# A change to a kernel

A Trainium2 kernel in raw Bass. Each change is traced through the code before it is run; then its result is given, and at the end why.

## The inputs

From the reference program:

~~~python
kernel_name = 'mk_xattn_ffn_d2_seqx_r8_f819a9'
~~~

The reference program's inputs, by name, type and shape:

~~~text
x: float32 [16, 128, 128]
ctx_1024: float32 [16, 77, 128]
fside_Bx16xSxS2_0: float32 [16, 16, 128, 77]
mask_Bx16xSxS2_bk0: bool [16, 16, 128, 77]
L0_xattn_Wq: float32 [1024, 128]
L0_xattn_Wk: float32 [1024, 128]
L0_xattn_Wv: float32 [1024, 128]
L0_xattn_Wo: float32 [128, 1024]
L0_xattn_bo: float32 [128]
L0_ffn_wqkv: float32 [2, 128, 1536]
L0_ffn_q_scale: float32 [2, 64]
L0_ffn_k_scale: float32 [2, 64]
L0_ffn_wo: float32 [2, 512, 128]
L0_ffn_ln_g: float32 [2, 128]
L0_ffn_ln_b: float32 [2, 128]
L0_ffn_w1: float32 [2, 128, 682]
L0_ffn_b1: float32 [2, 682]
L0_ffn_w2: float32 [2, 341, 128]
L0_ffn_b2: float32 [2, 128]
L1_xattn_Wq: float32 [128, 128]
L1_xattn_bq: float32 [128]
L1_xattn_Wk: float32 [128, 128]
L1_xattn_bk: float32 [128]
L1_xattn_Wv: float32 [128, 128]
L1_xattn_bv: float32 [128]
L1_xattn_Wo: float32 [128, 128]
L1_xattn_bo: float32 [128]
L1_ffn_clip_x: float32 [1]
L1_ffn_clip_down: float32 [1]
L1_ffn_w_gate: float32 [352, 128]
L1_ffn_w_up: float32 [352, 128]
L1_ffn_w_down: float32 [128, 352]
~~~

## The kernel

This version passes the check below. Parts that the changes do not touch are left out, as marked.

~~~python
from contextlib import ExitStack
import concourse.bass as bass
from concourse import mybir
ALU = mybir.AluOpType
ACT = mybir.ActivationFunctionType
AX = mybir.AxisListType
F32 = mybir.dt.float32
BF16 = mybir.dt.bfloat16
U8 = mybir.dt.uint8
MASKED = -1.0e30
LN_EPS = 1e-5
WINDOW = 64
# ... lines 13 to 15 left out
def need(eng, sem, value):
    if not isinstance(value, int) or value > 0:
        eng.wait_ge(sem, value)
# ... lines 19 to 26 left out
class Core:
    def __init__(self, nc, ctx, B, T, D, M):
        self.nc, self.sems, self.kept = nc, [], []
        self.B, self.T, self.D, self.M = B, T, D, M
# ... lines 31 to 36 left out
        self.half = self.sb(ctx, "half", [128, 32])
# ... lines 38 to 40 left out
        self.bank = [ctx.enter_context(nc.psum_tensor(f"bank{i}", [128, 512], F32)) for i in range(8)]
    def sb(self, ctx, name, shape, dt=F32):
        return ctx.enter_context(self.nc.sbuf_tensor(name, shape, dt))
    def sem(self, name):
        self.sems.append(self.nc.alloc_semaphore(name=name))
        return self.sems[-1]
# ... lines 47 to 58 left out
        self.core, self.ctx, self.name = core, ctx, name
# ... lines 60 to 71 left out
        D, T, DH = core.D, core.T, dram["cos"].shape[2]
# ... lines 73 to 87 left out
class FfnWeights(Weights):
    def __init__(self, core, ctx, dram, layer):
        super().__init__(core, ctx, f"c{layer}")
        D, T = core.D, core.T
# ... lines 92 to 94 left out
        self.sizes = [min(self.W, self.HID - c * self.W) for c in range(self.CH)]
# ... lines 96 to 101 left out
    def load(self, sp, dram):
# ... lines 103 to 107 left out
        for c, n in enumerate(self.sizes):
# ... lines 109 to 115 left out
        D = core.D
# ... lines 117 to 123 left out
class QuantisedWeights(Weights):
    QMAX = 127.0
    ROUND = 1.5 * 2.0 ** 23
    def __init__(self, core, ctx, dram):
        super().__init__(core, ctx, "e")
        D, I = core.D, dram["w_gate"].shape[0]
        self.CH = CH = -(-I // 128)
        self.sizes = [min(128, I - 128 * c) for c in range(CH)]
# ... lines 132 to 141 left out
    def fill(self, pool):
        for i in range(2):
            self.core.nc.gpsimd.memset(self.wgu[self.sizes[-1]:128, i, self.CH - 1, :], 1.0).then_inc(self.filled, 1)
            pool.wait_ge(self.filled, i + 1)
    def load(self, sp, dram):
# ... lines 147 to 149 left out
        for i, w in enumerate(("w_gate", "w_up")):
            for c, n in enumerate(self.sizes):
# ... lines 152 to 156 left out
    def quantise(self, dve, part):
        nc, CH, D = self.core.nc, self.CH, self.core.D
        rows = self.wgu[:, :, :, :].rearrange("i w c d -> i (w c) d")
        wd = self.wd[:, :]
        if part == 0:
# ... lines 162 to 164 left out
        if part == 1:
            nc.vector.tensor_reduce(self.top[:, 2 * CH:], wd, AX.X, ALU.max, apply_absolute_value=True).then_inc(self.steps, 1)
            dve.wait_ge(self.steps, 2)
            nc.vector.tensor_scalar(self.scale[:, :], self.top[:, :], 1.0 / self.QMAX, None, ALU.mult).then_inc(self.steps, 1)
            dve.wait_ge(self.steps, 3)
            nc.vector.reciprocal(self.inv[:, :], self.scale[:, :]).then_inc(self.steps, 1)
            nc.vector.tensor_scalar(self.diag[:, :], self.core.eye[:, :], self.scale[:, 2 * CH:], None,
                                    ALU.mult).then_inc(self.steps, 1)
        if part == 2:
            dve.wait_ge(self.steps, 5)
            nc.vector.tensor_tensor(rows, rows, self.inv[:, 0:2 * CH].unsqueeze(2).to_broadcast([128, 2 * CH, D]),
                                    ALU.mult).then_inc(self.steps, 1)
        if part == 3:
            nc.vector.tensor_scalar(wd, wd, self.inv[:, 2 * CH:], None, ALU.mult).then_inc(self.steps, 1)
        if part >= 4:
            op0, a, op1, b = ((ALU.max, -self.QMAX - 1.0, ALU.min, self.QMAX),
                              (ALU.add, self.ROUND, ALU.subtract, self.ROUND))[part // 2 - 2]
            tile = (rows, wd)[part % 2]
            dve.wait_ge(self.steps, part + 2)
# ... lines 184 to 193 left out
def cross_attention_0(core, dram, later):
    nc, B, T, D, M = core.nc, core.B, core.T, core.D, core.M
# ... lines 196 to 202 left out
    pj, ps, pt, po = core.bank[0:2], core.bank[2:4], core.bank[4:6], core.bank[6:8]
# ... lines 204 to 206 left out
    def sem(name):
        return core.sem("a_" + name)
# ... lines 209 to 254 left out
    out_full, x_made = sem("out_full"), sem("x_made")
# ... lines 256 to 258 left out
    KT1 = slice(G * M, G * M + M)
    ROW = slice(512 - D, 512)
    def heads(g):
        return slice(G * g, G * g + G)
# ... lines 263 to 268 left out
    with nc.Block() as block:
# ... lines 270 to 304 left out
        def _(pool):
            nc.gpsimd.memset(core.half[:, :], -0.5).then_inc(filled, 1)
# ... lines 307 to 311 left out
            def body(k, par, hk):
                for g in range(NG):
                    b, gg = next_group(k, g)
                    if has(b, B):
                        pool.wait_ge(p_inverse, b * NG + (gg + 1))
                        nc.gpsimd.tensor_tensor(p[:, gg, :, :], p[:, gg, :, :],
                                                rec[:, gg, :].unsqueeze(2).to_broadcast([T, G, M]),
                                                ALU.mult).then_inc(p_normed, 1)
                    b, gg, _, _ = ahead(k, par, hk, g)
                    if has(b, B):
                        pool.wait_ge(s_topped, b * NG + (gg + 1))
                        nc.gpsimd.tensor_tensor(p[:, gg, :, :], p[:, gg, :, :],
                                                top[:, gg, :].unsqueeze(2).to_broadcast([T, G, M]),
                                                ALU.subtract).then_inc(s_shifted, 1)
                    if g == 1 and has(k - 2, B):
                        pool.wait_ge(x_var, k - 1)
                        nc.gpsimd.tensor_tensor(rs1[:, :], ve1[:, :], core.half[:, 0:1], ALU.pow).then_inc(x_root, 1)
                    if isinstance(k, int) and k == 0:
                        four = slice(4 * g, 4 * g + 4)
                        pool.wait_ge(normed, B)
                        pool.wait_ge(wo_loaded, 32)
                        nc.gpsimd.tensor_tensor(x[:, four, :], x[:, four, :], bo[:, :].unsqueeze(1).to_broadcast([T, 4, D]),
                                                ALU.add).then_inc(bo_added, 1)
            sweep(pool, body, **STEPS)
        @block.scalar
        def _(act):
# ... lines 338 to 340 left out
            def body(k, par, hk):
                n, other = k + 1, 1 - par
                for g in range(NG):
# ... lines 344 to 347 left out
                    for i in range(2):
                        four = slice(4 * i, 4 * i + 4)
# ... lines 350 to 353 left out
                        if g == 1 and has(n, B):
                            act.wait_ge(k_full, n * 2 + (i + 1))
                            for r in range(2):
                                rows = slice(DK * r, DK * r + DK)
# ... lines 358 to 379 left out
        def _(dve):
# ... lines 381 to 383 left out
            def body(k, par, hk):
                n, other = k + 1, 1 - par
                for g in range(NG):
# ... lines 387 to 404 left out
                    if g == 1 and has(n, B):
                        dve.wait_ge(k1_full, n + 1)
                        nc.vector.tensor_scalar(core.kT1[:, n, :], ps[1][:, KT1], bk1[:, 0:1], None, ALU.add).then_inc(k1_out, 1)
                    if g == 2 and has(n, B):
                        dve.wait_ge(v1_full, n + 1)
                        nc.vector.tensor_tensor(core.v1[:, n, :], ps[0][0:M, ROW], bv1[:, :], ALU.add)
                    if g == 3 and isinstance(k, int) and k == 1:
                        dve.wait_ge(bo_added, B // 4)
                    if g == 3 and has(k - 1, B):
                        dve.wait_ge(out_full, k)
                        nc.vector.tensor_tensor(x[:, k - 1, :], x[:, k - 1, :], ps[1][:, ROW], ALU.add).then_inc(x_made, 1)
                    if has(b, B):
                        dve.wait_ge(unit_loaded[bp], hb * 48 + 48)
                        need(dve, p_turned, b * NG + (gg + 1 - NG))
                        nc.vector.tensor_tensor(p[:, gg, :, :], ps[gg % 2][:, 0:G * M].rearrange("t (h m) -> t h m", m=M),
                                                gate[:, bp, heads(gg), :], ALU.mult).then_inc(s_gated, 1)
                    b1, g1 = next_group(k, g)
                    if has(b1, B):
                        dve.wait_ge(p_made, b1 * NG + (g1 + 1))
                        nc.vector.tensor_reduce(total[:, g1, :], p[:, g1, :, :], AX.X, ALU.add).then_inc(p_summed, 1)
                    if g == 1 and has(k - 2, B):
                        dve.wait_ge(x_mean, k - 1)
                        nc.vector.tensor_scalar(ve1[:, :], mv1[:, 1:2], LN_EPS, None, ALU.add).then_inc(x_var, 1)
                    if has(b, B):
                        dve.wait_ge(s_gated, b * NG + (gg + 1))
                        nc.vector.scalar_tensor_tensor(p[:, gg, :, :], mask[:, bp, heads(gg), :], MASKED, p[:, gg, :, :],
                                                       ALU.mult, ALU.add).then_inc(s_masked, 1)
# ... lines 432 to 434 left out
                    if g == 2 and has(k - 2, B):
                        dve.wait_ge(x_root, k - 1)
                        nc.vector.tensor_scalar(y[:, k - 2, :], x[:, k - 2, :], mv1[:, 0:1], rs1[:, 0:1],
                                                ALU.subtract, ALU.mult).then_inc(y_made, 1)
# ... lines 439 to 446 left out
        def _(pe):
# ... lines 448 to 469 left out
            def body(k, par, hk):
                n, other = k + 1, 1 - par
                for g in range(NG):
# ... lines 473 to 489 left out
                    if g == 3 and has(k - 1, B):
# ... lines 491 to 495 left out
                        m.then_inc(out_full, 1)
# ... lines 497 to 531 left out
def norm_stream(core, name, y_into_x=False, arrived=None):
    nc, B, D = core.nc, core.B, core.D
# ... lines 534 to 537 left out
    def join(engine, i):
        four = slice(4 * i, 4 * i + 4)
        engine.tensor_tensor(x[:, four, :], x[:, four, :], y[:, four, :], ALU.add).then_inc(added, 1)
    def on_vector(dve, i):
        if i < FOURS:
# ... lines 543 to 556 left out
            nc.vector.tensor_scalar(mv[:, 4 * i:4 * i + 4, 1], mv[:, 4 * i:4 * i + 4, 1], LN_EPS, None,
                                    ALU.add).then_inc(varied, 1)
        if i:
            dve.wait_ge(rooted, i)
            for b in range(4 * i - 4, 4 * i):
                nc.vector.tensor_scalar(y[:, b, :], x[:, b, :], mv[:, b, 0:1], rs[:, b:b + 1],
                                        ALU.subtract, ALU.mult).then_inc(normed, 1)
    def on_pool(pool, i):
# ... lines 565 to 568 left out
        nc.gpsimd.tensor_tensor(rs[:, 4 * i:4 * i + 4], mv[:, 4 * i:4 * i + 4, 1], core.half[:, 0:4],
                                ALU.pow).then_inc(rooted, 1)
    return on_vector, on_pool, normed
def turn_stream(core, name, src, shifted, banks, made=None):
    nc, B, T, D = core.nc, core.B, core.T, core.D
    hT = core.hT
    turned, out = core.sem(name + "_turned"), core.sem(name + "_out")
    lo, hi = slice(0, D // 2), slice(D // 2, D)
# ... lines 577 to 585 left out
    def on_scalar(act, i):
        act.wait_ge(turned, i + 1)
        bank = banks[i][:, :].rearrange("d (b t) -> d b t", t=T)
        if shifted:
            nc.scalar.activation(hT[lo, 4 * i:4 * i + 4, :], bank[lo, :, :], ACT.Copy)
            nc.scalar.activation(hT[hi, 4 * i:4 * i + 4, 1:T], bank[hi, :, 0:T - 1], ACT.Copy).then_inc(out, 1)
        else:
            nc.scalar.activation(hT[:, 4 * i:4 * i + 4, :], bank, ACT.Copy).then_inc(out, 1)
    return on_tensor, on_scalar, out
def local_attention(core, weights, layer):
    nc, B, T, D = core.nc, core.B, core.T, core.D
# ... lines 597 to 603 left out
    b_oT, b_v, b_o, b_q, b_k, b_p = (core.bank[i] for i in (0, 1, 2, 3, 4, 7))
    b_s = core.bank[5:7]
# ... lines 606 to 608 left out
    def sem(name):
        return core.sem(f"b{layer}_{name}")
# ... lines 611 to 646 left out
    out_full, y_made = sem("out_full"), sem("y_made")
    STEPS = dict(first=-1, last=B + 1, steady=3, pairs=(B - 6) // 2)
    with nc.Block() as block:
        @block.gpsimd
        def _(pool):
# ... lines 652 to 656 left out
            def body(k, par, hk):
# ... lines 658 to 660 left out
                for i in range(2):
                    pool.wait_ge(qk_out, n * 2 + (i + 1))
                    need(pool, both_made, k * 2 + (i + 1))
                    for r in range(2):
                        at, of = slice(32 * r, 32 * r + 32), slice(32 - 32 * r, 64 - 32 * r)
                        m = nc.gpsimd.tensor_tensor(tmp[:, i, :, at], raw[:, other, i, :, of],
                                                    tb[:, i, at].unsqueeze(1).to_broadcast([T, H, 32]), ALU.mult)
                    m.then_inc(sin_made, 1)
                pool.wait_ge(bounded, n + 1)
                nc.gpsimd.tensor_tensor(ri[:, other, :, :], ss[:, other, :, :],
                                        core.half[:, 0:2 * H].rearrange("t (i h) -> t i h", i=2),
                                        ALU.pow).then_inc(rooted, 1)
                for i in range(2):
                    pool.wait_ge(both_made, n * 2 + (i + 1))
                    pool.wait_ge(rooted, n + 1)
                    nc.gpsimd.tensor_tensor(rot[:, other, i, :, :], rot[:, other, i, :, :],
                                            ri[:, other, i, :].unsqueeze(2).to_broadcast([T, H, DH]),
                                            ALU.mult).then_inc(rot_made, 1)
            sweep(pool, body, **STEPS)
        @block.scalar
        def _(act):
            act.wait_ge(filled, 3)
            turn_act(act, 0)
            def body(k, par, hk):
# ... lines 685 to 688 left out
                def raw_out(i):
                    bank, full = ((b_q, q_full), (b_k, k_full))[i]
# ... lines 691 to 693 left out
                    nc.scalar.activation(raw[:, other, i, :, :].rearrange("t h d -> t (h d)"), bank[:, :],
# ... lines 695 to 716 left out
                if has(k, B):
# ... lines 718 to 720 left out
                    for r in range(2):
                        rows = slice(64 * r, 64 * r + 64)
# ... lines 723 to 731 left out
        def _(dve):
            def stage(n, place):
                need(dve, v_full, n - 1)
                nc.vector.tensor_scalar(hs[:, place, :], hT[:, n, :], 1.0, None, ALU.mult).then_inc(h_staged, 1)
# ... lines 736 to 738 left out
            nc.vector.tensor_tensor(ta[:, :, :], cos[:, :, :], gain[:, :, :], ALU.mult).then_inc(tables, 1)
            for r in range(2):
                at, of = slice(32 * r, 32 * r + 32), slice(32 - 32 * r, 64 - 32 * r)
                nc.vector.tensor_tensor(tb[:, :, at], sin[:, :, at], gain[:, :, of], ALU.mult).then_inc(tables, 1)
# ... lines 743 to 746 left out
            def body(k, par, hk):
                n, other = k + 1, 1 - par
                def shifted(u, g):
# ... lines 750 to 754 left out
                    nc.vector.tensor_tensor(p[:, g, :, :], s, top[:, g, :].unsqueeze(2).to_broadcast([T, G, T]),
                                            ALU.subtract).then_inc(s_shifted, 1)
                def outputs(g):
# ... lines 758 to 763 left out
                    nc.vector.tensor_tensor(o[:, other, g * G:g * G + G, :], src[:, :, 0:DH],
                                            rec[:, g, :].unsqueeze(2).to_broadcast([T, G, DH]),
                                            ALU.mult).then_inc(o_out, 1)
                if has(k - 1, B):
                    shifted(k - 1, 1)
                if has(n, B):
                    for i in range(2):
                        dve.wait_ge(qk_out, n * 2 + (i + 1))
                        need(dve, q_turned if i == 0 else k_turned, k)
                        nc.vector.tensor_tensor(rot[:, other, i, :, :], raw[:, other, i, :, :],
                                                ta[:, i, :].unsqueeze(1).to_broadcast([T, H, DH]),
                                                ALU.mult).then_inc(cos_made, 1)
# ... lines 776 to 782 left out
                if has(n, B):
                    dve.wait_ge(squared, n + 1)
                    need(dve, rooted, n - 1)
                    nc.vector.tensor_reduce(ss[:, other, :, :], sq[:, :, :, :], AX.X, ALU.add).then_inc(summed, 1)
# ... lines 787 to 790 left out
                if has(n, B):
                    for i in range(2):
                        dve.wait_ge(cos_made, n * 2 + (i + 1))
                        dve.wait_ge(sin_made, n * 2 + (i + 1))
                        nc.vector.tensor_tensor(rot[:, other, i, :, :], rot[:, other, i, :, :], tmp[:, i, :, :],
                                                ALU.add).then_inc(both_made, 1)
                if has(k - 2, B):
                    dve.wait_ge(out_full, k - 1)
                    nc.vector.tensor_tensor(y[:, k - 2, :], y[:, k - 2, :], b_oT[:, 0:D], ALU.add).then_inc(y_made, 1)
# ... lines 800 to 805 left out
        def _(pe):
# ... lines 807 to 809 left out
            def body(k, par, hk):
                n, other = k + 1, 1 - par
                def project(i):
                    bank, out, was, full = ((b_q, qT_out, n - 1, q_full), (b_k, kz_out, k * 2, k_full),
                                            (b_v, v_out, n, v_full))[i]
                    need(pe, out, was)
                    nc.tensor.matmul(bank[:, :], hs[:, other, :], w[:, i * F:i * F + F]).then_inc(full, 1)
# ... lines 817 to 877 left out
                if has(k - 2, B):
# ... lines 879 to 881 left out
                    m.then_inc(out_full, 1)
# ... lines 883 to 889 left out
def local_ffn(core, weights, layer):
    nc, T, D = core.nc, core.T, core.D
# ... lines 892 to 894 left out
    HID, CH, W, sizes = weights.HID, weights.CH, weights.W, weights.sizes
# ... lines 896 to 898 left out
    b_sh, b_hT, b_g, b_a, b_out = core.bank[0], core.bank[1], core.bank[2:4], core.bank[4:6], core.bank[6]
# ... lines 900 to 902 left out
    def sem(name):
        return core.sem(f"c{layer}_{name}")
# ... lines 905 to 916 left out
    out_full, out_added, y_made = sem("out_full"), sem("out_added"), sem("y_made")
    STEPS = dict(first=-1, last=U + 1, steady=2, pairs=(U - 4) // 2)
    def chunk(bank, c):
        return bank[c // 2][0:sizes[c], c % 2 * N:c % 2 * N + N]
    with nc.Block() as block:
        @block.gpsimd
        def _(pool):
            def body(k, par, hk):
                n = k + 1
                if has(n, U):
                    pool.wait_ge(varied, n + 1)
                    nc.gpsimd.tensor_tensor(rs[:, :], mv[:, :, 1], core.half[:, 0:J], ALU.pow).then_inc(rooted, 1)
            sweep(pool, body, **STEPS)
        @block.scalar
        def _(act):
            weights.wait(act)
            def body(k, par, hk):
# ... lines 934 to 939 left out
                if has(k, U):
                    for c in range(CH):
# ... lines 942 to 944 left out
                        nc.scalar.activation(gl[0:sizes[c], c, :], chunk(b_g, c), ACT.Gelu,
                                             bias=b1g[0:sizes[c], c:c + 1]).then_inc(g_out, 1)
# ... lines 947 to 952 left out
        def _(dve):
            weights.wait(dve)
            def body(k, par, hk):
                n, other = k + 1, 1 - par
                if has(n, U):
                    need(dve, turned, k)
                    nc.vector.tensor_scalar(s[:, other, :, 0:D // 2], y[:, bass.ds(n * J, J), 0:D // 2], 1.0, None,
                                            ALU.mult).then_inc(low_made, 1)
# ... lines 961 to 972 left out
                    nc.vector.tensor_scalar(mv[:, :, 1], mv[:, :, 1], LN_EPS, None, ALU.add).then_inc(varied, 1)
                if has(k - 2, U):
                    dve.wait_ge(out_full, k - 1)
                    at = y[:, bass.ds((k - 2) * J, J), :]
                    nc.vector.tensor_tensor(at, at, b_out[:, 0:J * D].rearrange("t (j d) -> t j d", j=J),
                                            ALU.add).then_inc(out_added, 1)
                    dve.wait_ge(out_added, k - 1)
                    nc.vector.tensor_tensor(at, at, b2[:, :].unsqueeze(1).to_broadcast([T, J, D]), ALU.add).then_inc(y_made, 1)
                if has(n, U):
                    dve.wait_ge(rooted, n + 1)
                    for j in range(J):
                        m = nc.vector.tensor_scalar(s[:, other, j, :], s[:, other, j, :], mv[:, j, 0:1], rs[:, j:j + 1],
                                                    ALU.subtract, ALU.mult)
                    m.then_inc(normed, 1)
                if has(k, U):
                    for c in range(CH):
# ... lines 989 to 991 left out
                        if c == 0:
                            need(dve, out_full, k - 1)
                        nc.vector.scalar_tensor_tensor(hh[0:sizes[c], par, c, :], chunk(b_a, c), b1a[0:sizes[c], c:c + 1],
                                                       gl[0:sizes[c], c, :], ALU.add, ALU.mult).then_inc(h_made, 1)
            sweep(dve, body, **STEPS)
        @block.tensor
        def _(pe):
            weights.wait(pe)
            def narrow(j, place):
                for c in range(CH):
                    m = nc.tensor.matmul(b_out[:, j * D:j * D + D], hh[0:sizes[c], place, c, j * T:j * T + T],
                                         w2[0:sizes[c], c, :], start=(c == 0), stop=(c == CH - 1))
                return m
            def body(k, par, hk):
# ... lines 1006 to 1010 left out
                if has(k, U):
                    pe.wait_ge(hT_out, k + 1)
                    for bank, full, at, freed in ((b_g, g_full, HID, g_out), (b_a, a_full, 0, h_made)):
                        need(pe, freed, k * CH)
                        for c in range(CH):
                            m = nc.tensor.matmul(chunk(bank, c), w1[:, at + c * W:at + c * W + sizes[c]], hT[:, par, :])
# ... lines 1017 to 1028 left out
                if has(k - 1, U):
                    narrow(1, other).then_inc(out_full, 1)
            sweep(pe, body, **STEPS)
    core.end_stage(ctx)
def cross_attention_1(core, weights, last):
    nc, B, T, D, M = core.nc, core.B, core.T, core.D, core.M
# ... lines 1035 to 1038 left out
    b_q, b_s, b_pT, b_o, b_oT, b_out = core.bank[2:8]
# ... lines 1040 to 1042 left out
    def sem(name):
        return core.sem("d_" + name)
# ... lines 1045 to 1058 left out
    turn_pe, turn_act, hT_out = turn_stream(core, "d_h", y, False, [core.bank[0], core.bank[1]] * 2, normed)
# ... lines 1060 to 1064 left out
    out_full, x_made = sem("out_full"), sem("x_made")
    x_stats, x_mean, x_var, x_root, y_made = sem("x_stats"), sem("x_mean"), sem("x_var"), sem("x_root"), sem("y_made")
    STEPS = dict(first=-1, last=U + 2, steady=3, pairs=(U - 4) // 2)
    with nc.Block() as block:
        @block.gpsimd
        def _(pool):
            weights.wait(pool)
            for i in range(B // 4 + 1):
                if i < B // 4:
                    norm_pool(pool, i)
                if i:
                    four = slice(4 * i - 4, 4 * i)
                    pool.wait_ge(normed, 4 * i)
                    nc.gpsimd.tensor_tensor(x[:, four, :], x[:, four, :], bo[:, :].unsqueeze(1).to_broadcast([T, 4, D]),
                                            ALU.add).then_inc(bo_added, 1)
            def body(k, par, hk):
                if has(k - 3, U):
                    pool.wait_ge(x_var, k - 2)
                    nc.gpsimd.tensor_tensor(rs[:, :], mv[:, :, 1], core.half[:, 0:J], ALU.pow).then_inc(x_root, 1)
# ... lines 1084 to 1115 left out
        def _(dve):
            norm_dve(dve, 0)
            norm_dve(dve, 1)
            def body(k, par, hk):
                n, other = k + 1, 1 - par
                if has(k, U):
# ... lines 1122 to 1126 left out
                    nc.vector.tensor_scalar(low[:, :], top[:, :], -SCALE, None, ALU.mult).then_inc(s_low, 1)
# ... lines 1128 to 1136 left out
                if has(k - 3, U):
                    dve.wait_ge(x_stats, k - 2)
                    nc.vector.tensor_copy(seen[:, 1:2], eye[:, 0:1])
                    for j in range(J):
                        m = nc.vector.bn_aggr(mv[:, j, :], st[:, j, :])
                    m.then_inc(x_mean, 1)
                    dve.wait_ge(x_mean, k - 2)
                    nc.vector.tensor_scalar(mv[:, :, 1], mv[:, :, 1], LN_EPS, None, ALU.add).then_inc(x_var, 1)
                if has(k - 1, U):
                    dve.wait_ge(o_summed, k)
                    dve.wait_ge(o_full, k)
                    nc.vector.tensor_tensor(o[:, other, :, :], b_o[:, 0:J * D].rearrange("t (j d) -> t j d", d=D),
                                            rec[:, :].unsqueeze(2).to_broadcast([T, J, D]), ALU.mult).then_inc(o_out, 1)
                if isinstance(k, int) and k == 2:
                    dve.wait_ge(bo_added, B // 4)
                if has(k - 2, U):
                    dve.wait_ge(out_full, k - 1)
                    at = x[:, bass.ds((k - 2) * J, J), :]
                    nc.vector.tensor_tensor(at, at, b_out[:, 0:J * D].rearrange("t (j d) -> t j d", d=D),
                                            ALU.add).then_inc(x_made, 1)
                if has(k - 3, U):
                    dve.wait_ge(x_root, k - 2)
                    for j in range(J):
                        b = (k - 3) * J + j
                        m = nc.vector.tensor_scalar(y[:, b, :], x[:, b, :], mv[:, j, 0:1], rs[:, j:j + 1],
                                                    ALU.subtract, ALU.mult)
                    m.then_inc(y_made, 1)
                if isinstance(k, int) and k in (-1, 0, 1):
                    norm_dve(dve, k + 3)
            sweep(dve, body, **STEPS)
        @block.tensor
        def _(pe):
            turn_pe(pe, 0)
            pe.wait_ge(hT_out, 1)
            weights.wait(pe)
            def body(k, par, hk):
                n, other = k + 1, 1 - par
                if has(k - 1, U):
                    pe.wait_ge(p_made, k * J)
                    for j in range(J):
                        m = nc.tensor.transpose(b_pT[0:M, j * T:j * T + T], p[:, other, j, :], eye[:, :])
                    m.then_inc(p_turned, 1)
                if isinstance(k, int) and k == 1:
                    pe.wait_ge(hT_out, 2)
                if has(n, U):
                    need(pe, q_out, n)
                    nc.tensor.matmul(b_q[:, 0:J * T].rearrange("d (j t) -> d j t", t=T), wq[:, :],
                                     hT[:, bass.ds(n * J, J), :]).then_inc(q_full, 1)
                if has(k, U):
                    pe.wait_ge(q_out, k + 1)
                    need(pe, p_made, k * J)
                    for j in range(J):
                        m = nc.tensor.matmul(b_s[:, j * M:j * M + M], qT[:, par, j, :], core.kT1[:, k * J + j, :])
                    m.then_inc(s_full, 1)
                if has(k - 2, U):
                    pe.wait_ge(o_out, k - 1)
                    for j in range(J):
                        m = nc.tensor.transpose(b_oT[:, j * T:j * T + T], o[:, par, j, :], eye[:, :])
                    m.then_inc(o_turned, 1)
                if has(k - 1, U):
                    pe.wait_ge(pT_out, k)
                    need(pe, o_out, k - 1)
                    for j in range(J):
                        m = nc.tensor.matmul(b_o[:, j * D:j * D + D], pT[:, j, :], core.v1[:, (k - 1) * J + j, :])
                    m.then_inc(o_full, 1)
                if has(k - 2, U):
                    pe.wait_ge(oT_out, k - 1)
                    need(pe, x_made, k - 2)
                    for j in range(J):
                        m = nc.tensor.matmul(b_out[:, j * D:j * D + D], oT[:, j, :], wo[:, :])
                    m.then_inc(out_full, 1)
                if isinstance(k, int) and k in (0, 1, 2):
                    turn_pe(pe, k + 1)
                if isinstance(k, int) and k == 2:
                    pe.wait_ge(hT_out, B // 4)
            sweep(pe, body, **STEPS)
    core.end_stage(ctx)
def quantised_ffn(core, weights, out):
    nc, B, T, D = core.nc, core.B, core.T, core.D
    CH, sizes = weights.CH, weights.sizes
# ... lines 1217 to 1226 stand in the diff
    def sem(name):
        return core.sem("e_" + name)
    wgu, wd, s_w, diag = weights.wgu, weights.wd, weights.scale, weights.diag
    sig, silu = weights.sigmoid, sb("silu", [128, 2])
    wguT = sb("wguT", [D, 2, CH, 128], BF16)
    wdT = sb("wdT", [128, CH, D], BF16)
    ones = sb("ones", [128, 128])
    s_d = sb("s_d", [T, D])
    near = sb("near", [128, 2])
    far = sb("far", [128, 2])
    s_a = sb("s_a", [128, 2])
    i_a = sb("i_a", [128, 2])
    s_gu = sb("s_gu", [128, 2 * CH])
    t0 = sb("t0", [D, B * T])
    xq = sb("xq", [D, B * T], BF16)
    sl = sb("sl", [128, 2, N])
    us = sb("us", [128, N])
    h = sb("h", [128, CH, B * T])
    near_h = sb("near_h", [128, CH * NT])
    hq = sb("hq", [128, CH, B * T], BF16)
    res = sb("res", [T, 2, PER, D])
    filled, w_turned, w_out = sem("filled"), sem("w_turned"), sem("w_out")
    turn_pe, turn_act, hT_out = turn_stream(core, "e_h", y, False, [core.bank[0], core.bank[1]] * 2)
    d_full = sem("d_full")
    a_near, a_far, a_steps = sem("a_near"), sem("a_far"), sem("a_steps")
    q_scaled, q_rounded, q_made = sem("q_scaled"), sem("q_rounded"), sem("q_made")
    g_full, u_full, g_out, u_out, h_near = sem("g_full"), sem("u_full"), sem("g_out"), sem("u_out"), sem("h_near")
    h_dve, h_pool = sem("h_dve"), sem("h_pool")
# ... lines 1255 to 1263 stand in the diff
    NP = CH * NT
    EVERY = 3
    def by_pool(n):
        return -(-n // EVERY)
# ... lines 1268 to 1282 stand in the diff
            pool.wait_ge(filled, 1)
            nc.gpsimd.memset(near_h[:, :], 0.0).then_inc(filled, 1)
            pool.wait_ge(filled, 2)
            pool.wait_ge(a_near, 1)
            nc.gpsimd.partition_all_reduce(far[:, 0:1], near[:, 0:1], 128, bass.bass_isa.ReduceOp.max).then_inc(a_far, 1)
            for i in range(0, NP, EVERY):
                c, rows, cols = piece(i)
                pool.wait_ge(g_out, i + 1)
                pool.wait_ge(u_out, by_pool(i + 1))
                nc.gpsimd.tensor_tensor(h[rows, c, cols], us[rows, :], sl[rows, i % 2, :], ALU.mult).then_inc(h_pool, 1)
            pool.wait_ge(a_near, 2)
            pool.wait_ge(a_far, 1)
            nc.gpsimd.partition_all_reduce(far[:, 1:2], near[:, 1:2], 128, bass.bass_isa.ReduceOp.max).then_inc(a_far, 1)
            for t in range(NT - 1):
                pool.wait_ge(out_scaled, t + 1)
                nc.gpsimd.tensor_tensor(res[:, t % 2, :, :], res[:, t % 2, :, :], x[:, PER * t:PER * t + PER, :],
                                        ALU.add).then_inc(out_made, 1)
        @block.scalar
        def _(act):
            nc.scalar.activation(silu[:, :], weights.sigmoid[:, :], ACT.Silu)
            for i in range(B // 4):
                turn_act(act, i)
            for i in range(3):
                act.wait_ge(w_turned, i + 1)
                if i < 2:
                    nc.scalar.activation(wguT[:, i, :, :].rearrange("d c i -> d (c i)"), b_w[i % 2][:, 0:CH * 128],
                                         ACT.Copy).then_inc(w_out, 1)
                else:
                    nc.scalar.activation(wdT[:, :, :].rearrange("i c d -> i (c d)"), b_w[0][:, 0:CH * D],
                                         ACT.Copy).then_inc(w_out, 1)
            for t in range(NT):
                act.wait_ge(q_rounded, t + 1)
                nc.scalar.activation(xq[:, t * N:t * N + N], t0[:, t * N:t * N + N], ACT.Copy,
                                     bias=-ROUND).then_inc(q_made, 1)
            for i in range(NP):
                c, rows, cols = piece(i)
                act.wait_ge(g_full, i + 1)
                need(act, h_pool, by_pool(i - 1))
                need(act, h_dve, i - 1 - by_pool(i - 1))
                nc.scalar.activation(sl[rows, i % 2, :], b_g[i % 2][rows, :], ACT.Silu, scale=s_gu[rows, c:c + 1]).then_inc(g_out, 1)
                if i % EVERY == 0:
                    act.wait_ge(u_full, i + 1)
                    need(act, h_pool, by_pool(i))
                    nc.scalar.activation(us[rows, :], b_u[i % 2][rows, :], ACT.Copy,
                                         scale=s_gu[rows, CH + c:CH + c + 1]).then_inc(u_out, 1)
            def over_scale(t):
                c, rows, cols = piece(CH * t + CH - 1)
                nc.scalar.activation(h[rows, c, cols], h[rows, c, cols], ACT.Copy, scale=i_a[rows, 1:2],
                                     bias=ROUND).then_inc(hq_act, 1)
            act.wait_ge(a_steps, 7)
            over_scale(0)
            for i in range(NP):
                c, rows, cols = piece(i)
                act.wait_ge(hq_rounded, i + 1)
                nc.scalar.activation(hq[rows, c, cols], h[rows, c, cols], ACT.Copy, bias=-ROUND).then_inc(hq_made, 1)
                if c == 0 and i + CH < NP:
                    over_scale(i // CH + 1)
        @block.vector
        def _(dve):
            nc.vector.tensor_reduce(near[:, 0:1], y[:, :, :].rearrange("t b d -> t (b d)"), AX.X, ALU.max,
                                    apply_absolute_value=True).then_inc(a_near, 1)
            dve.wait_ge(filled, 2)
            dve.wait_ge(a_far, 1)
            def scale_of(a, steps):
                nc.vector.scalar_tensor_tensor(s_a[:, a:a + 1], far[:, a:a + 1], 1.0 / QMAX, sig[:, a:a + 1],
                                               ALU.mult, ALU.mult).then_inc(a_steps, 1)
                dve.wait_ge(a_steps, steps + 1)
                nc.vector.reciprocal(i_a[:, a:a + 1], s_a[:, a:a + 1]).then_inc(a_steps, 1)
            def rounded(to, of, by, n, scaled, done):
                nc.vector.tensor_scalar(to, of, by, QMAX, ALU.mult, ALU.min).then_inc(scaled, 1)
                dve.wait_ge(scaled, n + 1)
                nc.vector.tensor_scalar(to, to, -QMAX - 1.0, ROUND, ALU.max, ALU.add).then_inc(done, 1)
            scale_of(0, 0)
            nc.vector.tensor_scalar(s_gu[:, :], s_w[:, 0:2 * CH], s_a[:, 0:1], None, ALU.mult).then_inc(a_steps, 1)
            dve.wait_ge(a_steps, 3)
            for t in range(NT):
                cols = slice(t * N, t * N + N)
                dve.wait_ge(hT_out, t + 1)
                rounded(t0[:, cols], hTf[:, cols], i_a[:, 0:1], t, q_scaled, q_rounded)
            def largest(i):
                c, rows, cols = piece(i)
                if i % EVERY == 0:
                    dve.wait_ge(h_pool, by_pool(i + 1))
                else:
                    dve.wait_ge(h_dve, i + 1 - by_pool(i + 1))
                nc.vector.tensor_reduce(near_h[rows, i:i + 1], h[rows, c, cols], AX.X, ALU.max,
                                        apply_absolute_value=True).then_inc(h_near, 1)
            for i in range(NP):
                if i % EVERY == 0:
                    continue
                c, rows, cols = piece(i)
                dve.wait_ge(u_full, i + 1)
                dve.wait_ge(g_out, i + 1)
                nc.vector.scalar_tensor_tensor(h[rows, c, cols], b_u[i % 2][rows, :], s_gu[rows, CH + c:CH + c + 1],
                                               sl[rows, i % 2, :], ALU.mult, ALU.mult).then_inc(h_dve, 1)
                if i % EVERY == EVERY - 1:
                    largest(i - EVERY + 1)
                largest(i)
            dve.wait_ge(h_near, NP)
            nc.vector.tensor_reduce(near[:, 1:2], near_h[:, :], AX.X, ALU.max).then_inc(a_near, 1)
            dve.wait_ge(a_far, 2)
            scale_of(1, 3)
            dve.wait_ge(d_full, 1)
            dve.wait_ge(a_steps, 5)
            nc.vector.tensor_scalar(s_d[:, :], b_out[1][:, 0:D], s_a[:, 1:2], None, ALU.mult).then_inc(a_steps, 2)
            dve.wait_ge(a_steps, 7)
            def scaled_out(t):
                dve.wait_ge(out_full, t + 1)
                need(dve, written[t % 2], 16 * (t // 2))
                bank = b_out[t % 2][:, :].rearrange("t (b d) -> t b d", d=D)
                nc.vector.tensor_tensor(res[:, t % 2, :, :], bank, s_d[:, :].unsqueeze(1).to_broadcast([T, PER, D]),
                                        ALU.mult).then_inc(out_scaled, 1)
            for i in range(NP):
                c, rows, cols = piece(i)
                if c < CH - 1:
                    rounded(h[rows, c, cols], h[rows, c, cols], i_a[rows, 1:2], i - i // CH, hq_scaled, hq_rounded)
                else:
                    dve.wait_ge(hq_act, i // CH + 1)
                    nc.vector.tensor_scalar(h[rows, c, cols], h[rows, c, cols], ROUND - QMAX - 1.0, ROUND + QMAX,
# ... lines 1402 to 1411 stand in the diff
                turn_pe(pe, i)
            pe.wait_ge(hT_out, B // 4)
            for i in range(2):
                for c in range(CH):
                    m = nc.tensor.transpose(b_w[i][:, c * 128:c * 128 + 128], wgu[:, i, c, :], eye[:, :])
                m.then_inc(w_turned, 1)
            pe.wait_ge(w_out, 1)
            for c in range(CH):
                m = nc.tensor.transpose(b_w[0][0:sizes[c], c * D:c * D + D], wd[:, 128 * c:128 * c + sizes[c]], eye[:, :])
            m.then_inc(w_turned, 1)
            pe.wait_ge(w_out, 2)
            pe.wait_ge(filled, 2)
            nc.tensor.matmul(b_out[1][:, 0:D], ones[:, :], diag[:, :]).then_inc(d_full, 1)
            pe.wait_ge(w_out, 3)
            for i in range(NP):
                c, rows, cols = piece(i)
                pe.wait_ge(q_made, i // CH + 1)
                last = i - 2
                need(pe, g_out, last + 1)
                if last >= 0 and last % EVERY == 0:
                    pe.wait_ge(u_out, by_pool(last + 1))
                elif last >= 0:
                    pe.wait_ge(h_dve, last + 1 - by_pool(last + 1))
                for bank, w, full in ((b_g, 0, g_full), (b_u, 1, u_full)):
                    nc.tensor.matmul(bank[i % 2][rows, :], wguT[:, w, c, rows], xq[:, cols]).then_inc(full, 1)
            pe.wait_ge(a_steps, 7)
            for t in range(NT):
                pe.wait_ge(hq_made, CH * (t + 1))
# ... lines 1440 to 1448 stand in the diff
    B, T, D = dram["x"].shape
    M = dram["ctxT"].shape[2]
    with ExitStack() as ctx:
        core = Core(nc, ctx, B, T, D, M)
        later = LaterWeights(core, ctx, dram)
        cross_attention_0(core, dram, later)
        for layer, (attention, ffn) in enumerate(later.layers):
            local_attention(core, attention, layer)
            local_ffn(core, ffn, layer)
        cross_attention_1(core, later.second, later.quantised)
        quantised_ffn(core, later.quantised, out)
        nc.clear_and_free_semaphores(core.kept)
def layout(inputs):
    import numpy as np
    def arr(name):
        return np.asarray(inputs[name])
    B, T, D = arr("x").shape
    M = arr("ctx_1024").shape[1]
    H = arr("fside_Bx16xSxS2_0").shape[1]
    DH = arr("L0_ffn_q_scale").shape[1]
    f32 = np.float32
    place = np.arange(DH // 2, dtype=f32) * f32(2)
    token = np.arange(T, dtype=f32)
    turn = token[:, None] * (f32(1) / f32(10000) ** (place / f32(DH)))[None, :]
    base = (place + f32(0.4 * DH)) / f32(1.4 * DH)
    grow = base[None, :] ** ((token - f32(T // 2)) / f32(WINDOW // 2))[:, None]
    cos = np.stack([np.cos(turn) * grow * f32(QK_SCALE), np.cos(turn) / grow], axis=1)
    sin = np.stack([np.sin(turn) * grow * f32(QK_SCALE), np.sin(turn) / grow], axis=1)
    back = np.arange(T)[:, None] - np.arange(T)[None, :]
    return {
        "cos": np.concatenate([cos, cos], axis=-1).astype(f32),
        "sin": np.concatenate([-sin, sin], axis=-1).astype(f32),
        "far": np.where((back < 0) | (back > WINDOW), f32(MASKED), f32(0)),
        "down": np.eye(T, k=1, dtype=f32),
        "ln_g": arr("L0_ffn_ln_g"),
        "ln_b": arr("L0_ffn_ln_b"),
        "w1": arr("L0_ffn_w1"),
        "b1": arr("L0_ffn_b1"),
        "w2": arr("L0_ffn_w2"),
        "b2": arr("L0_ffn_b2"),
        "wqkv": arr("L0_ffn_wqkv"),
        "wo": arr("L0_ffn_wo"),
        "qk_gain": np.stack([arr("L0_ffn_q_scale"), arr("L0_ffn_k_scale")], axis=1),
        "x": arr("x"),
        "eye": np.eye(128, dtype=np.float32),
        "ctxT": arr("ctx_1024").transpose(0, 2, 1),
        "gate": arr("fside_Bx16xSxS2_0").transpose(0, 2, 1, 3),
        "mask": arr("mask_Bx16xSxS2_bk0").transpose(0, 2, 1, 3).reshape(B, T, H * M),
        "WqT0": arr("L0_xattn_Wq").T,
        "WkT0": arr("L0_xattn_Wk").T,
        "WvT0": arr("L0_xattn_Wv").T,
        "WoT0": arr("L0_xattn_Wo").T,
        "bo0": arr("L0_xattn_bo"),
        "Wq1": arr("L1_xattn_Wq"),
        "bq1": arr("L1_xattn_bq"),
        "Wo1": arr("L1_xattn_Wo"),
        "bo1": arr("L1_xattn_bo"),
        "clip_x": arr("L1_ffn_clip_x"),
        "clip_down": arr("L1_ffn_clip_down"),
        "w_gate": arr("L1_ffn_w_gate"),
        "w_up": arr("L1_ffn_w_up"),
        "w_down": arr("L1_ffn_w_down"),
        "Wk1": arr("L1_xattn_Wk"),
        "bk1": arr("L1_xattn_bk"),
        "Wv1": arr("L1_xattn_Wv"),
        "bv1": arr("L1_xattn_bv"),
    }
def kernel(**inputs):
    import numpy as np
    import concourse.bacc as bacc
    from concourse.bass_utils import run_bass_kernel_spmd
    nc = bacc.Bacc("TRN2", target_bir_lowering=False, num_devices=1)
    arrays = {f"in_{k}": np.ascontiguousarray(a) for k, a in layout(inputs).items()}
    dram = {k[3:]: nc.dram_tensor(k, a.shape, mybir.dt.from_np(a.dtype), kind="ExternalInput").ap()
            for k, a in arrays.items()}
    out = nc.dram_tensor("out", inputs["x"].shape, F32, kind="ExternalOutput").ap()
    program(nc, dram, out)
    result = run_bass_kernel_spmd(nc, [arrays], core_ids=[0])
    return result.results[0]["out"]
~~~

## The check

Each version is built for the chip and then run in the instruction-level simulator with its race detector on. The run must end, and the outputs must be finite and agree with the reference within bounds. A version can fail by a data race, a semaphore race, a deadlock, NaN or inf, wrong values, a read of memory that it has not written, or a refusal by the build. The simulator fills memory that was never written with NaN and refuses most reads of bytes that still belong to an earlier tile.

## Change 1, to the kernel above

~~~diff
--- before.py
+++ after.py
@@ -1217,10 +1217,12 @@
     NT = 4
     N = B * T // NT
     PER = B // NT
+    HALF = PER // 2
     QMAX, ROUND = weights.QMAX, weights.ROUND
     x, y, hT, eye = core.x, core.y, core.hT, core.eye
     b_w = core.bank[0:2]
     b_g, b_u, b_out = core.bank[2:4], core.bank[4:6], core.bank[6:8]
+    b_half = b_w[0]
     ctx = ExitStack()
     def sb(name, shape, dt=F32):
         return core.sb(ctx, "e_" + name, shape, dt)
@@ -1255,9 +1257,8 @@
     hq_scaled, hq_act, hq_rounded, hq_made = sem("hq_scaled"), sem("hq_act"), sem("hq_rounded"), sem("hq_made")
     last_made = sem("last_made")
     out_full, out_scaled, out_made = sem("out_full"), sem("out_scaled"), sem("out_made")
-    written = [sem("written0"), sem("written1")]
+    written, last_written = [sem("written0"), sem("written1")], sem("last_written")
     hTf = hT[:, :, :].rearrange("d b t -> d (b t)")
-    xf = x[:, :, :].rearrange("t b d -> t (b d)")
     def piece(i):
         t, c = divmod(i, CH)
         return c, slice(0, sizes[c]), slice(t * N, t * N + N)
@@ -1268,15 +1269,18 @@
     with nc.Block() as block:
         @block.sync
         def _(sp):
-            for t in range(NT):
-                if t < NT - 1:
-                    sp.wait_ge(out_made, t + 1)
-                else:
-                    sp.wait_ge(last_made, 1)
+            for t in range(NT - 1):
+                sp.wait_ge(out_made, t + 1)
                 sp.dma_start(out[PER * t:PER * t + PER, :, :].rearrange("b t d -> t b d"),
                              res[:, t % 2, :, :]).then_inc(written[t % 2], 16)
-            for w in written:
-                sp.wait_ge(w, 16 * NT // 2)
+            for half in range(2):
+                sp.wait_ge(last_made, half + 1)
+                b = PER * (NT - 1) + HALF * half
+                sp.dma_start(out[b:b + HALF, :, :].rearrange("b t d -> t b d"),
+                             res[:, (NT - 1) % 2, HALF * half:HALF * half + HALF, :]).then_inc(last_written, 16)
+            sp.wait_ge(written[0], 16 * (NT // 2))
+            sp.wait_ge(written[1], 16 * (NT // 2 - 1))
+            sp.wait_ge(last_written, 32)
         @block.gpsimd
         def _(pool):
             nc.gpsimd.memset(ones[:, :], 1.0).then_inc(filled, 1)
@@ -1402,10 +1406,19 @@
                                             ALU.max, ALU.min).then_inc(hq_rounded, 1)
                 if i % CH == CH - 1 and i > CH:
                     scaled_out(i // CH - 1)
-            scaled_out(NT - 1)
-            dve.wait_ge(out_scaled, NT)
-            nc.vector.tensor_tensor(res[:, (NT - 1) % 2, :, :], res[:, (NT - 1) % 2, :, :], x[:, PER * (NT - 1):, :],
-                                    ALU.add).then_inc(last_made, 1)
+            t = NT - 1
+            need(dve, written[t % 2], 16 * (t // 2))
+            for half in range(2):
+                part = slice(HALF * half, HALF * half + HALF)
+                dve.wait_ge(out_full, t + 1 + half)
+                nc.vector.tensor_tensor(res[:, t % 2, part, :],
+                                        (b_out[t % 2], b_half)[half][:, :].rearrange("t (b d) -> t b d", d=D)[:, part, :],
+                                        s_d[:, :].unsqueeze(1).to_broadcast([T, HALF, D]),
+                                        ALU.mult).then_inc(out_scaled, 1)
+                dve.wait_ge(out_scaled, t + 1 + half)
+                nc.vector.tensor_tensor(res[:, t % 2, part, :], res[:, t % 2, part, :],
+                                        x[:, PER * t + HALF * half:PER * t + HALF * half + HALF, :],
+                                        ALU.add).then_inc(last_made, 1)
         @block.tensor
         def _(pe):
             for i in range(B // 4):
@@ -1440,9 +1453,12 @@
                 need(pe, out_scaled, t - 1)
                 for j in range(PER):
                     b = PER * t + j
+                    bank = b_half if t == NT - 1 and j >= HALF else b_out[t % 2]
                     for c in range(CH):
-                        m = nc.tensor.matmul(b_out[t % 2][:, j * D:j * D + D], hq[0:sizes[c], c, b * T:b * T + T],
+                        m = nc.tensor.matmul(bank[:, j * D:j * D + D], hq[0:sizes[c], c, b * T:b * T + T],
                                              wdT[0:sizes[c], c, :], start=(c == 0), stop=(c == CH - 1))
+                    if t == NT - 1 and j == HALF - 1:
+                        m.then_inc(out_full, 1)
                 m.then_inc(out_full, 1)
     core.end_stage(ctx)
 def program(nc, dram, out):
~~~

### Trace

1. The hunks, in order.
 - Setup: adds `HALF = PER // 2` and `b_half = b_w[0]`, which is `core.bank[0]`.
 - Names: adds semaphore `last_written` and removes `xf`.
 - Sync: three whole DMAs for t = 0..2, then two half DMAs from `res` slot 1, then new final waits on `written[0]`, `written[1]` and `last_written`.
 - Vector: `scaled_out(NT - 1)` and the single add become two halves, touching `res`, `b_out[1]`, `b_half`, `s_d`, `x`, `out_full`, `out_scaled` and `last_made`.
 - Tensor: for t = 3 and j >= HALF the matmuls go to `b_half`, and `out_full` gets an extra increment at j = HALF-1.

2. Sizes. `turn_stream` gets `[core.bank[0], core.bank[1]] * 2`, four banks for B // 4 turns, so B = 16 fits. `ones` is [128, 128], and `diag` comes from `eye` and feeds a matmul D wide, so T = D = 128 fits. Then NT = 4, PER = 4, N = 512, HALF = 2, and PER * D = 512 fp32, one full bank. `HALF` divides PER exactly, so two halves cover blocks 12..15.

3. Names. Is the removed `xf` still used? The body of `quantised_ffn` is printed in full between the text and the diff, and every use of x is `x[:, ...]`. Nothing reads `xf`. `b_half` is assigned after `b_w`. The new local `t = NT - 1` inside the vector function does not disturb `scaled_out(t)`, which has its own parameter, nor `piece`, which makes its own t.

4. Count of `out_full`. PE increments once at the end of t = 0, 1 and 2: values 1, 2, 3. At t = 3, j = 1, after the c loop, `m` is the last matmul of block 13, and the increment gives 4. At the end, the `m` of j = 3 gives 5. These are two different instructions. The vector engine waits `t + 1 + half`: 4 for half 0 and 5 for half 1. The PE skill page says matmuls complete in program order, so value 4 means that j = 0 and j = 1 have landed in `b_out[1]`, and 5 means that j = 2 and 3 have landed in `b_half`.

5. Placement of columns. PE writes `bank[:, j * D:j * D + D]`. For j = 2, 3 in bank 0 these are columns 256..511. Vector half 1 reads `b_half` rearranged to [T, 4, D] and sliced `part` = 2:4, the same columns 256..511. Half 0 reads `b_out[1]` at part 0:2, columns 0..255. No unwritten column is read. The stale second half of `b_out[1]` is not read either.

6. Is bank 0 free when PE first writes it at t = 3? Earlier users are the hT turns, drained by `pe.wait_ge(hT_out, B // 4)`, and the weight turns in `b_w[0]`: the copy of i = 0, then the `wd` transposes read by the `wdT` copy. PE executes `pe.wait_ge(w_out, 3)` before the gate and up matmuls, and the scalar engine's third `w_out` increment sits on that last copy. No later printed line of scalar or vector touches `b_w`. Free.

7. Is `b_out[1]` free at t = 3? `need(pe, out_scaled, t - 1)` asks for 2, which the vector engine reaches with `scaled_out(1)`, the last reader of t = 1's data. The earlier read into `s_d` is closed by `pe.wait_ge(a_steps, 7)`.

8. Bank conflict. After `out_full` = 4 the vector engine reads bank 7 while PE writes bank 0. The PSUM page makes a collision a matter of same bank and quadrant, so two banks are clean. That is where the split matters: had both halves stayed in bank 7 the read would have met the writes of j = 2 and 3. The condition `t == NT - 1 and j >= HALF` moves exactly those. Half 1's read starts only when PE has nothing left.

9. Accumulation bits. In bank 0 the group of j = 2 starts with `start=(c == 0)` and finishes its CH matmuls before j = 3 starts. The second start clears bits of the whole bank but no open group is there. The same holds for j = 0 and 1 in bank 7.

10. Count of `out_scaled`. Calls of `scaled_out(i // CH - 1)` give t = 0, 1, 2, provided CH is at least 2, as `c < CH - 1` and `i > CH` are built for; value 3. Half 0's multiply makes 4, and the wait is 4. Half 1's multiply makes 5, and the wait is 5. Each add thus reads its product only after completion, which the DVE page demands for a same-engine read after write. Pool waits for 1, 2, 3 only, so the values 4 and 5 disturb nobody.

11. `res` slot 1. The t = 1 content was written by vector, summed by pool (`out_made` = 2) and sent by the sync DMA on `written[1]`. `need(dve, written[t % 2], 16 * (t // 2))` waits `written[1]` >= 16 before either half overwrites the slot. Only one DMA increments `written[1]` now, so 16 is its full count. The pool's t = 2 add works on slot 0.

12. Half 1 against the first last DMA. The DMA reads `res[:, 1, 0:2, :]` while the vector engine writes `res[:, 1, 2:4, :]`. The byte ranges are disjoint.

13. Sync side. `last_made` rises to 1 and 2 on the adds; sync waits 1 and then 2. b = 12 and 14, with two rows each: `out[12:14]` and `out[14:16]`. Source and destination are both [128, 2, 128]. Together with t = 0..2 all 16 rows are written once.

14. Final waits. `written[0]` gets t = 0 and t = 2, so 32 = 16 * 2. `written[1]` gets 16 = 16 * (2 - 1). `last_written` gets two DMAs. Could two DMAs in flight sharing a semaphore mislead a wait? The DMA page's warning concerns a partial wait. Here the only wait is 32, the sum of both, which cannot be met early. On `written[0]`, the t = 2 DMA follows `out_made` 3, which follows `scaled_out(2)`, which needed `written[0]` >= 16, so the two are ordered.

15. Deadlock. PE at t = 3 needs `hq_made` = 4 * CH and `out_scaled` 2; the vector engine finishes all `hq_rounded` work in its loop before waiting on `out_full` 4. Within the loop, `scaled_out(2)` comes after the last rounding and of `out_full` waits only for 3. No cycle arises.

16. Operands. The multiply takes one PSUM input and one SBUF input with fp32 SBUF output. The slice of x is `x[:, 12 + 2 * half : 14 + 2 * half, :]`, in bounds. One more semaphore is allocated; `end_stage` and the stage's release are in left-out lines, and its count cannot be formed, but the growth is one.

17. Weighing. No fault was met in counts, ranges, banks or orders. The riskiest new access is PE's write of bank 0 at t = 3 beside the vector read of bank 7; the first is closed by `pe.wait_ge(w_out, 3)`, the second by the move to a separate bank. The forecast is that the version passes.

Verdict before the run: it passes the check (chance of passing: 95 in 100).

### Result

The version passed the check.

## Why change 1 passed

A near version failed with a data race:

~~~text
PsumBankConflict: PSUM bank conflict (core 0): DVE READ(bank7) and the earlier PE WRITE(bank7) both use PSUM bank 7, partitions 0-31, and nothing orders them: the earlier instruction is PE instruction #3018 and engine DVE is only synchronized with PE instructions through #3012.
Prior Instruction I-7334 :  PE Matmult out=[dt.float32@bank7_set+384:[[512, 128], [1, 128]]] in=[dt.bfloat16@e_wdT_set+256:[[384, 96], [1, 128]], dt.bfloat16@e_hq_set+6016:[[6144, 96], [1, 128]]] start_tensor_calc=False stop_tensor_calc=True tile_size=(128, 128) tile_position=(0, 0)  update:S[e_out_full]++1
[cut]
~~~

From that version to this one:

~~~diff
--- before.py
+++ after.py
@@ -1223,4 +1223,5 @@
     b_w = core.bank[0:2]
     b_g, b_u, b_out = core.bank[2:4], core.bank[4:6], core.bank[6:8]
+    b_half = b_w[0]
     ctx = ExitStack()
     def sb(name, shape, dt=F32):
@@ -1412,5 +1413,5 @@
                 dve.wait_ge(out_full, t + 1 + half)
                 nc.vector.tensor_tensor(res[:, t % 2, part, :],
-                                        b_out[t % 2][:, :].rearrange("t (b d) -> t b d", d=D)[:, part, :],
+                                        (b_out[t % 2], b_half)[half][:, :].rearrange("t (b d) -> t b d", d=D)[:, part, :],
                                         s_d[:, :].unsqueeze(1).to_broadcast([T, HALF, D]),
                                         ALU.mult).then_inc(out_scaled, 1)
@@ -1453,6 +1454,7 @@
                 for j in range(PER):
                     b = PER * t + j
+                    bank = b_half if t == NT - 1 and j >= HALF else b_out[t % 2]
                     for c in range(CH):
-                        m = nc.tensor.matmul(b_out[t % 2][:, j * D:j * D + D], hq[0:sizes[c], c, b * T:b * T + T],
+                        m = nc.tensor.matmul(bank[:, j * D:j * D + D], hq[0:sizes[c], c, b * T:b * T + T],
                                              wdT[0:sizes[c], c, :], start=(c == 0), stop=(c == CH - 1))
                     if t == NT - 1 and j == HALF - 1:
~~~

The weak place is the early half read. `m.then_inc(out_full, 1)` at `j == HALF - 1` raises `out_full` to 4, and vector half 0 then reads `b_out[1]`, bank 7, while PE still has blocks j = 2 and 3 to compute. What keeps this right is `bank = b_half if t == NT - 1 and j >= HALF else b_out[t % 2]`, which sends those writes to bank 0. The vector read follows with `(b_out[t % 2], b_half)[half]`, and half 1 waits for 5. Bank 0 is free by then because PE passed `pe.wait_ge(w_out, 3)`.

In the near version both halves stayed in bank 7. Its message names a DVE read of bank 7, ordered only through PE #3012, against PE #3018 writing `bank7_set+384`, the j = 3 block. The gap of six is two blocks times three chunks (the row length 6144 is CH * 16 * 128, so CH = 3). Half 0 reads columns 0..255, so the columns are disjoint and only the bank is shared. The deciding rule is in the Trainium skill's PSUM page: two engines must be ordered per bank and quadrant, not per address. The message applies it. That page measured errors and wrong reads on trn2 for such overlaps; for this kernel that is not run.

The trace in hindsight. Step 8 decided it, naming the exact conflict the near version hit: a half 0 read of bank 7 against the writes of j = 2 and 3. The recount agrees: `out_full` 4 and 5, `out_scaled` 3 then 4 and 5, final waits 32, 16 and 32. Step 2 inferred B = 16 and T = D = 128; the message's 6144, 384 and 6016 = 2 * 2048 + 15 * 128 fit that. Step 10 left CH open as at least 2; it is 3, giving calls at i = 5, 8 and 11. Step 16 left the semaphore total open because of left-out lines; the pass shows that the build accepts it.

To carry over. When a PSUM result is drained in parts while PE still computes the rest, check that the later matmuls either are ordered after the read or go to another bank or quadrant than the one being read, that the reader follows them there, and that the bank's earlier users are ordered before; disjoint columns are not enough.
